# A change to a kernel

A Trainium2 kernel in raw Bass. Each change is traced through the code before it is run; then its result is given, and at the end why.

## The inputs

From the reference program:

~~~python
kernel_name = 'mk_seq_preln_d2_jaxref_r8_2e0dbc'
~~~

The reference program's inputs, by name, type and shape:

~~~text
L0_attn_x: float32 [4, 1024, 128]
L0_attn_Wq: float32 [128, 128]
L0_attn_bq: float32 [128]
L0_attn_Wk: float32 [128, 128]
L0_attn_bk: float32 [128]
L0_attn_Wv: float32 [128, 128]
L0_attn_bv: float32 [128]
L0_attn_Wo: float32 [128, 128]
L0_attn_bo: float32 [128]
L0_ffn_Wr: float32 [128, 8]
L0_ffn_br: float32 [8]
L0_ffn_W1: float32 [8, 128, 128]
L0_ffn_b1: float32 [8, 128]
L0_ffn_W2: float32 [8, 128, 128]
L0_ffn_b2: float32 [8, 128]
L1_attn_Wq: float32 [128, 128]
L1_attn_Wk: float32 [128, 128]
L1_ffn_weight: float32 [128, 128]
L1_ffn_disha: float32 [64, 128]
~~~

## The kernel

This version passes the check below. Parts that the changes do not touch are left out, as marked.

~~~python
from collections import deque
from contextlib import ExitStack
import numpy as np
import concourse.bass as bass
from concourse import mybir
F32 = mybir.dt.float32
BF16 = mybir.dt.bfloat16
U32 = mybir.dt.uint32
ALU = mybir.AluOpType
ACT = mybir.ActivationFunctionType
AX = mybir.AxisListType
P = 128
B, S, D = 4, 1024, 128
H, HD = 16, 8
E, CAP = 8, B * S // 8
TILES = B * S // P
CH = 4
CW = CH * P
# ... lines 19 to 22 left out
KB = S // P
QC = S // CW
# ... lines 25 to 28 left out
AROWS = NPROD * HD + BIASROWS
SROWS = AROWS + MAXROWS
FILL = -3.0e38
# ... lines 32 to 37 left out
def constants():
# ... lines 39 to 53 left out
    after = np.stack([np.where(k > r + 64 * a, FILL, 0.0) for a in range(2)], 1)
    ahead = np.stack([np.where(r + 64 * a > k, FILL, 0.0) for a in range(2)], 1)
    at = np.arange(P) % 32
# ... lines 57 to 60 left out
    return {
# ... lines 62 to 71 left out
        "c_rank": np.tile((E - np.arange(E)).astype(np.float32), (P, 1)),
    }
def attention_units():
    out = []
    for slot, c in enumerate(range(QC - 1, -1, -1)):
        last = CH * (c + 1)
        mixed = [kb for pair in zip(range(last // 2), range(last - 1, last // 2 - 1, -1)) for kb in pair]
# ... lines 79 to 92 left out
UNITS = attention_units()
NU = len(UNITS)
FIRST = [min(u for u in range(NU) if UNITS[u][0] == s) for s in range(QC)]
# ... lines 96 to 101 left out
RING = 3
NPROBS = 4
VGROUP = 1
# ... lines 105 to 110 left out
EARLY_TIME = {"moments": ("dve", 1500), "power": ("pool", 1750), "scales": ("pool", 1000), "normal": ("pool", 800),
# ... lines 112 to 121 left out
def plan():
# ... lines 123 to 130 left out
    head, turn, held = 0, 0, [0] * RING
    exps_done, probs_done, pv_end, o_end, cut_end, rows_end = {}, {}, {}, {}, {}, {}
    order, exps_end, turn_use = [], {}, {}
    while s_todo or a_todo or v_todo or t_todo:
        ways = []
        if s_todo:
            n, u, heads = s_todo[0]
            g, slot = n * NU + u, UNITS[u][0]
            if (n, slot) in rows_end and (g < NPROBS or g - NPROBS in pv_end):
# ... lines 140 to 150 left out
                ready = max([ring_free[i] for i in banks] + [rows_end[n, slot] if u in FIRST else 0])
# ... lines 152 to 156 left out
        if v_todo:
            n, u = v_todo[0]
            if (n, u + VGROUP - 1) in probs_done:
                ready = max(probs_done[n, u + i] for i in range(VGROUP))
                if u in FIRST:
                    ready = max(ready, o_end.get(n * QC + UNITS[u][0] - 1, 0))
# ... lines 163 to 199 left out
        elif kind == "V":
# ... lines 201 to 214 left out
            for name in EARLY_AT.get(tick, []) if 0 <= b < EARLY else []:
                order.append(("E", n, name, b, int(name in EARLY_AT.get(tick - 1, []))))
                engine, time = EARLY_TIME.get(name, (None, 0))
# ... lines 218 to 228 left out
            elif name:
                order.append(("E", n, name, 0, c))
                engine, time = EARLY_TIME[name]
# ... lines 232 to 245 left out
def build(nc, x, Wq, bq, Wk, bk, Wv, bv, Wo, bo, Wr, br, W1, b1, W2, b2, W1q, W1k, Wf, disha, consts, out):
    ctx = ExitStack()
    with ctx:
        def sb(name, shape, dt=F32):
            return ctx.enter_context(nc.sbuf_tensor(name, shape, dt))
        def sem(name):
            return ctx.enter_context(nc.semaphore(name))
        bank2 = [ctx.enter_context(nc.psum_tensor(f"bank2_{i}", [P, 2 * CW], F32)) for i in range(2)]
        ring = ctx.enter_context(nc.psum_tensor("ring", [P, RING * CW], F32))
# ... lines 255 to 265 left out
        ident = sb("ident", [P, P])
# ... lines 267 to 297 left out
        o_in = [sem(f"o_in{b}") for b in range(B)]
# ... lines 299 to 304 left out
        def load_later_weights(queue):
# ... lines 306 to 315 left out
            for dst, src in loads:
                queue.dma_start(dst, src).then_inc(wts_in, 16)
# ... lines 318 to 326 left out
        x_in = [sem(f"x_in{b}") for b in range(B)]
        xres_in, fill_in, slots_clear = sem("xres_in"), sem("fill_in"), sem("slots_clear")
        scale = 1.0 / float(np.sqrt(np.float32(HD)))
# ... lines 330 to 333 left out
        NBUF = H // GH
# ... lines 335 to 337 left out
        parts_out = [sem(f"parts_out{b}") for b in range(B)]
# ... lines 339 to 343 left out
        def load_operands(sp, n):
# ... lines 345 to 347 left out
            for h in range(2):
                rows = slice(64 * h, 64 * h + HD * NPROD)
                for c in range(QC):
                    sp.dma_start(q_op[rows, buf, c, :, :],
                                 q_dram[n, h, :, :, :, CW * c:CW * c + CW].rearrange("j p d s -> (p d) j s")).then_inc(op_in[buf], 16)
# ... lines 353 to 367 left out
        with att:
# ... lines 369 to 371 left out
            mv = asb("mv0", [P, B, KB, 2])
            ve = asb("ve0", [P, B, KB])
            rs = asb("rs0", [P, B, KB])
            nt = asb("nt0", [P, 2, KB])
# ... lines 376 to 394 left out
            def prepare_sync(sp):
# ... lines 396 to 401 left out
                for h in range(2):
                    sp.dma_start(q_op[64 * h + HD * NPROD:64 * h + AROWS, :, :, :, :].rearrange("r n c p f -> r (n c p f)"),
                                 consts["c_qrows"].bitcast(BF16)[h]).then_inc(const_in, 16)
                    sp.dma_start(k_op[64 * h + HD * NPROD:64 * h + SROWS, :, :, :].rearrange("r n p s -> r (n p) s"),
                                 consts["c_krows"].bitcast(BF16).unsqueeze(1)
                                 .to_broadcast([BIASROWS + MAXROWS, 2 * NBUF, S])).then_inc(const_in, 16)
# ... lines 408 to 429 left out
            def load_residuals(sp, s):
                if s == 0:
                    sp.wait_ge(parts_out[B - 1], 16 * NSTORE)
# ... lines 433 to 451 left out
            def prepare_vector(dve):
# ... lines 453 to 457 left out
                def moments(b):
                    dve.wait_ge(x_in[b], 16)
                    for i in range(KB):
                        last = nc.vector.bn_stats(stats[:, b, i, :], xn[:, KB * b + i, :])
                    link(last)
                    for i in range(KB):
                        last = nc.vector.bn_aggr(mv[:, b, i, :], stats[:, b, i, :])
                    link(last)
                    nc.vector.tensor_scalar_add(ve[:, b, :], mv[:, b, :, 1], EPS).then_inc(var_ready, 1)
                def scales(b):
# ... lines 468 to 472 left out
                    nc.vector.scalar_tensor_tensor(nm[:, b, :], mv[:, b, :, 0], -1.0, r,
                                                   ALU.mult, ALU.mult).then_inc(moments_ready, 1)
# ... lines 475 to 481 left out
                def cut(k):
# ... lines 483 to 492 left out
                    for i in range(CH):
                        t = CH * k + i
                        dst = v_all[:, 4 * (t // KB):4 * (t // KB) + 4, t % KB, :, 0:HD]
# ... lines 496 to 540 left out
            def prepare_scalar(act):
                act.dma_start(ident[:, :], consts["c_ident"]).then_inc(w_in, 16)
# ... lines 543 to 550 left out
                nc.scalar.mul(bsc[:, 0:1], bqc[:, :], scale).then_inc(bias_ready, 1)
# ... lines 552 to 558 left out
                def norm_rows(k):
                    b = k // 2
                    act.wait_ge(moments_ready, b + 1)
                    for u in range(CH * k, CH * k + CH):
                        last = nc.scalar.activation(xn[:, u, :], xn[:, u, :], ACT.Identity,
                                                    bias=nm[:, b, u % KB:u % KB + 1],
                                                    scale=rs[:, b, u % KB:u % KB + 1])
                    last.then_inc(xn_by_act, 1)
                take(0)
                for k in range(CHUNKS):
# ... lines 569 to 573 left out
                    for z, ps in enumerate((psQ, psK)):
# ... lines 575 to 580 left out
                        nc.scalar.activation(parts[k // 2][:, z, 0, to], ps[k % 2], ACT.Identity,
                                             bias=bsc[:, z:z + 1], scale=sc).then_inc(hi_ready, 1)
# ... lines 583 to 595 left out
            psS = ring[:, :].rearrange("p (k f) -> p k f", k=RING)
# ... lines 597 to 599 left out
            def _(sp):
                def rows_of_maxima(n, slot):
                    c = QC - 1 - slot
                    sp.wait_ge(ring_read, TURN[n, slot])
                    for h in range(2):
                        for m in range(MAXROWS):
                            r = (h * MAXROWS + m) * 2 * CH
                            dst = q_op[64 * h + AROWS + m:64 * h + AROWS + m + 1, n % NBUF, c, :, :]
# ... lines 608 to 612 left out
                def load_reciprocals(b):
# ... lines 614 to 619 left out
                    sp.dma_start(r["rdb"], rden_dram[b].unsqueeze(0).to_broadcast([HD, H, S])).then_inc(rdb_in, 16)
# ... lines 621 to 660 left out
            def _(pe):
# ... lines 662 to 690 left out
                def turn_maxima(n, slot, use):
                    bank, free, _ = use
                    if free:
                        pe.wait_ge(ring_read, free)
# ... lines 695 to 698 left out
                def scores(n, u, heads, use):
                    slot, c, kb, q0, w, diag = UNITS[u]
                    buf = n % NBUF
                    bank0, free, _ = use
                    if u in FIRST:
                        pe.wait_ge(m_in[slot], 16 * NMIN * (n + 1))
                    if free:
                        pe.wait_ge(ring_read, free)
# ... lines 707 to 734 left out
                for kind, n, *args in ORDER:
# ... lines 736 to 743 left out
                    elif kind == "E" and args[0] == "project":
# ... lines 745 to 747 left out
                        if free:
                            pe.wait_ge(ring_read, free)
# ... lines 750 to 783 left out
            def _(act):
                def exps(n, u, heads, use):
# ... lines 786 to 792 left out
                    dst = probs[:, u % NPROBS, h0:h0 + len(heads), pairs[0]:pairs[-1] + 1, 0:w]
                    nc.scalar.activation(dst, src, ACT.Exp).then_inc(ring_read, 1)
                def maxima_rows(n, slot, use):
# ... lines 796 to 799 left out
                    nc.scalar.copy(mrows[:, slot, :], psS[0:NROW, bank, :].bitcast(BF16)[:, 0:P]).then_inc(ring_read, 1)
# ... lines 801 to 807 left out
                for kind, n, *args in ORDER:
# ... lines 809 to 814 left out
                    elif kind == "E" and args[0] == "project":
                        _, b, c, (bank, _, turn) = args
                        act.wait_ge(ring_fill, turn)
                        nc.scalar.copy(r["st"][:, c, :], psS[:, bank, :]).then_inc(ring_read, 1)
            @block.gpsimd
            def _(pool):
                links = [0]
                def mask(n, u):
                    pool.wait_ge(ring_read, EXPS_END[n, u])
                    tri = probs[:, u % NPROBS, :, :, 0:P].rearrange("p h j q -> p (h j) q")
                    nc.gpsimd.affine_select(out=tri, in_=tri, compare_op=ALU.is_ge, fill=0.0, base=0,
                                            pattern=[[0, GH], [1, P]], channel_multiplier=-1).then_inc(masked, 1)
                def cut_maxima(n, slot):
# ... lines 828 to 831 left out
                    first = neg_max[:, n % 2, slot, 0, :, :, :].rearrange("p h j t -> p h (j t)")
                    hi, mid = mparts[:, slot, :, 0, :], mparts[:, slot, :, 1, :]
                    if slot == 0:
                        pool.wait_ge(low_ready, n + 1)
                        first = low_max[:, n % 2, :, :]
                    nc.gpsimd.tensor_copy(hi, first).then_inc(cut_chain, 1)
                    links[0] += 1
                    pool.wait_ge(cut_chain, links[0])
                    nc.gpsimd.tensor_tensor(mid, first, hi, ALU.subtract).then_inc(cut_ready, 1)
                def add_bias(b, c):
# ... lines 842 to 846 left out
                    nc.gpsimd.tensor_tensor(x1, x1, w["bob"][:, :].unsqueeze(1).to_broadcast([P, CH, D]),
                                            ALU.add).then_inc(xb_ready, 1)
                def divide(b, c):
# ... lines 850 to 852 left out
                    nc.gpsimd.tensor_tensor(ot[:, b, to], ot[:, b, to], r["rdb"][:, to], ALU.mult).then_inc(at_ready, 1)
                def add_projected(c, turn):
# ... lines 855 to 857 left out
                    nc.gpsimd.tensor_tensor(x1, x1, r["st"][:, c, :].rearrange("p (i d) -> p i d", i=CH), ALU.add).then_inc(x1_ready, 1)
# ... lines 859 to 872 left out
                for kind, n, *args in ORDER:
# ... lines 874 to 877 left out
                    elif kind == "E":
# ... lines 879 to 886 left out
                        elif name == "normal":
                            last = nc.gpsimd.tensor_scalar(r["xn2"][:, c, :], rows[:, c, X1:X1 + D], r["mv2"][:, c, 0:1],
                                                           r["nt2"][:, 1, c:c + 1], ALU.subtract, ALU.mult)
                            if c % CH == CH - 1:
                                last.then_inc(xn2_ready, 1)
                        elif name == "bias":
# ... lines 893 to 898 left out
        later_stages(nc, ctx, sb, sem, w, dict(
            rows=rows, ot=ot, den=den, ident=ident, half_pow=half_pow, banks=half + [b0, b1_, b2_, b3],
            wts_in=wts_in, o_in=o_in, xb_ready=xb_ready, rden_ready=rden_ready, n_later=NLATER,
            slots_clear=slots_clear, slots_dram=slots_dram, x1_dram=x1_dram, y_dram=y_dram, router=router, place_counts=place_counts,
# ... lines 903 to 911 stand in the diff
            followers[a].append(i)
    rank = {}
    def height(i):
# ... lines 915 to 933 stand in the diff
    items = {("reciprocal", 0): ("dve", 960, LANDED, []), ("fold", 0): ("dve", 900, 1500, [])}
    group = {k: g for g, ks in enumerate(GROUPS) for k in ks}
    K0 = QC * EARLY
    for k in range(CHUNKS):
        if k >= K0:
            items["rb", k] = ("pe", 1400, 0, [("reciprocal", 0)] + [("divide", k - 1)] * (k > K0))
            items["divide", k] = ("dve", 650, 0, [("rb", k)])
        items["project", k] = ("pe", 1350, 0, [("divide", k)] * (k >= K0) + [("add", k - 4)] * (k >= 4))
        items["add", k] = ("dve", 2300, 0, [("project", k)])
        items["apply", k] = ("act", 1700, 0, [("scales", group[k])])
        items["turned", k] = ("pe", 1250, 0, [("apply", k)] + [("take", k - 2)] * (k >= 2))
        items["columns", k] = ("act", 600, 0, [("turned", k)] + [("logits", k - 2)] * (k >= 2))
        items["logits", k] = ("pe", 1300, 0, [("columns", k)])
        items["take", k] = ("dve", 220, 0, [("logits", k)])
    for g, ks in enumerate(GROUPS):
        items["power", g] = ("pool", 250 + 780 * len(ks), 0, [("add", ks[-1])])
        items["scales", g] = ("dve", 800, 0, [("power", g)])
    for r in range(B):
        items["choose", r] = ("dve", 2000, 0, [("take", QC * r + QC - 1)])
        items["exps", r] = ("act", 280, 0, [("choose", r)])
        items["counts", r] = ("pe", 1200, 0, [("choose", r), ("fold", 0)] + [("place", r - 1)] * (r > 0))
        items["place", r] = ("dve", 2100, 0, [("counts", r), ("exps", r)])
# ... lines 956 to 962 left out
    for _, _, _, after in items.values():
# ... lines 964 to 966 left out
class Router:
# ... lines 968 to 973 left out
    def moments(self, dve, k):
        nc, r, rows = self.nc, self.r, self.rows
        for u in range(CH * k, CH * k + CH):
            last = nc.vector.bn_stats(r["stats2"][:, u, :], rows[:, u, X1:X1 + D])
        self.link(dve, last)
        for u in range(CH * k, CH * k + CH):
            last = nc.vector.bn_aggr(r["mv2"][:, u, :], r["stats2"][:, u, :])
        self.link(dve, last)
        c = slice(CH * k, CH * k + CH)
        nc.vector.tensor_scalar_add(r["ve2"][:, c], r["mv2"][:, c, 1], EPS).then_inc(self.sems["ve2_ready"], 1)
    def choose(self, dve, b):
# ... lines 985 to 992 left out
        self.link(dve, nc.vector.tensor_tensor(hot[:, c, :], hot[:, c, :], w["rank"][:, :].unsqueeze(1).to_broadcast([P, n, E]), ALU.mult))
# ... lines 994 to 996 left out
        if b < EARLY:
            by_expert = hot[:, c, :].rearrange("p u e -> p e u")
            if b == 0:
                self.link(dve, nc.vector.tensor_reduce(seen[:, 1, :], by_expert, AX.X, ALU.add))
            else:
                self.link(dve, nc.vector.tensor_reduce(more, by_expert, AX.X, ALU.add))
                self.link(dve, nc.vector.tensor_tensor(seen[:, b + 1, :], seen[:, b, :], more, ALU.add))
            self.link(dve, nc.vector.tensor_copy(seenb[:, b + 1, :], seen[:, b + 1, :]))
    def place(self, dve, b, counts):
# ... lines 1006 to 1009 left out
        nc.vector.tensor_reduce(col[:, 2, c], ex[:, c, :], AX.X, ALU.add)
        self.link(dve, nc.vector.tensor_tensor(pos[:, c, :], counts, hot[:, c, :], ALU.mult))
        nc.vector.reciprocal(col[:, 3, c], col[:, 2, c])
        self.link(dve, nc.vector.tensor_reduce(col[:, 4, c], pos[:, c, :], AX.X, ALU.add))
        self.link(dve, nc.vector.tensor_scalar(col[:, 5, c], col[:, 4, c], float(CAP), None, ALU.is_lt))
        nc.vector.tensor_tensor(gate[:, c], col[:, 5, c], col[:, 3, c], ALU.mult)
        self.link(dve, nc.vector.tensor_scalar(col[:, 1, c], col[:, 1, c], -float(CAP), float(CAP * E + NOWHERE), ALU.mult, ALU.add))
        self.link(dve, nc.vector.tensor_tensor(col[:, 4, c], col[:, 4, c], col[:, 1, c], ALU.add))
        self.link(dve, nc.vector.scalar_tensor_tensor(col[:, 4, c], col[:, 5, c], -float(NOWHERE), col[:, 4, c], ALU.mult, ALU.add))
        nc.vector.tensor_copy(self.rows[:, c, GATE], gate[:, c])
# ... lines 1020 to 1037 stand in the diff
        shared[k] for k in ("rows", "ot", "den", "ident", "half_pow", "banks", "slots_dram", "x1_dram", "y_dram"))
    wts_in, o_in, xb_ready, rden_ready, n_later, slots_clear = (
        shared[k] for k in ("wts_in", "o_in", "xb_ready", "rden_ready", "n_later", "slots_clear"))
    wo, wr, brb, rank, sel, incl, ones = (w[k] for k in ("wo", "wr", "brb", "rank", "sel", "incl", "ones"))
# ... lines 1042 to 1048 stand in the diff
    router, place_counts = shared["router"], shared["place_counts"]
    back = sb("back", [P, TILES], U32)
    es = rows[:, :, :].rearrange("p (e a) f -> p e a f", a=CH)
    xgt, hid = sb("xgt", [P, 2, CW]), sb("hid", [P, 2, CW])
    yb = sb("yb", [P, 2, CH, D])
    ye = sb("ye", [P, E, CH, D])
    x2 = xn2
    stats, mv = sb("stats1", [P, 2, TILES, 6]), sb("mv1", [P, 2, TILES, 2])
    ve, rs, nt = sb("ve1", [P, 2, TILES]), sb("rs1", [P, 2, TILES]), sb("nt1", [P, 2, 2, TILES])
    XE, DEEP = 4, 2
    xe = sb("xe", [P, XE, CH, D + 4])
# ... lines 1060 to 1066 stand in the diff
    t2_psum, xt2_ready, lg_psum, lg_taken, pos_psum, row_by_dve = (
        sem(n) for n in ("t2_psum", "xt2_ready", "lg_psum", "lg_taken", "pos_psum", "row_by_dve"))
    at_ready, x1_ready, x1_out, ve2_ready, pw2_ready, xn2_ready = (
# ... lines 1070 to 1072 left out
    es_in = [sem(f"es_in{e}") for e in range(E)]
    g_psum, xgt_ready, z_psum, hid_ready, y_psum, yb_ready, ye_ready, y_out = (
        sem(n) for n in ("g_psum", "xgt_ready", "z_psum", "hid_ready", "y_psum", "yb_ready", "ye_ready", "y_out"))
# ... lines 1076 to 1086 stand in the diff
    psProj, psRb, psT2 = banks[0:4], banks[6], banks[4:6]
    psFold = psPos = banks[7]
    psBack = banks[6]
# ... lines 1090 to 1092 left out
    def _(sp):
        for k in range(CHUNKS):
            sp.wait_ge(x1_ready, k + 1)
            sp.dma_start(x1_dram[CW * k:CW * k + CW, :].rearrange("(u p) d -> p u d", p=P),
                         rows[:, CH * k:CH * k + CH, X1:X1 + D]).then_inc(x1_out, 16)
        sp.wait_ge(x1_out, 16 * CHUNKS)
        for j in range(CHUNKS):
# ... lines 1100 to 1103 left out
            for q in range(B):
                src = x1_dram[S * q:S * q + S, :].rearrange("(u t) d -> t u d", t=32)
                sp.dma_start(x2[32 * q:32 * q + 32, CH * j:CH * j + CH, :], src[:, CH * j:CH * j + CH, :]).then_inc(x2_in[j], 16)
        sp.wait_ge(scattered, 16 * TILES)
# ... lines 1108 to 1113 left out
        for j in range(CHUNKS):
            sp.wait_ge(res_ready, j + 1)
            for q in range(B):
                dst = out[q].rearrange("(u t) d -> t u d", t=32)[:, CH * j:CH * j + CH, :]
                sp.dma_start(dst, res[32 * q:32 * q + 32, j % 2, :, :]).then_inc(res_out[j % 2], 16)
        for i in range(2):
            sp.wait_ge(res_out[i], 16 * B * CHUNKS // 2)
    @block.gpsimd
    def _(pool):
# ... lines 1123 to 1127 left out
        def send_rows(u):
            if u < TILES - CH:
                pool.wait_ge(row_ready, u + 1)
            else:
                pool.wait_ge(row_by_dve, u - (TILES - CH) + 1)
# ... lines 1133 to 1135 left out
        def fetch(j):
# ... lines 1137 to 1139 left out
            pool.wait_ge(x2_in[j], 16 * B)
            for u in range(CH * j, CH * j + CH):
                nc.gpsimd.indirect_dma_start(
                    out=x2[:, u, :], out_offset=None, in_=y_dram,
                    in_offset=bass.IndirectOffsetOnAxis(ap=back[:, u:u + 1], axis=0),
                    bounds_check=E * CAP - 1, oob_is_err=False).then_inc(y_in[j], 16)
        def root(z, j):
# ... lines 1147 to 1156 stand in the diff
                power(i)
            elif name == "send":
                send_rows(i)
        for name, j in LAST_ORDER:
            if name == "g":
# ... lines 1162 to 1169 stand in the diff
    def _(dve):
        chain = [0]
        def link(ins):
# ... lines 1173 to 1175 left out
        def divide(k):
            c = k - K0
            dve.wait_ge(rb_psum, c + 1)
            nc.vector.tensor_tensor(at[:, c, :], ot[:, EARLY, CW * c:CW * c + CW], psRb, ALU.mult).then_inc(at_ready, 1)
        def add(k):
# ... lines 1181 to 1184 left out
            nc.vector.tensor_tensor(x1, x1, psProj[k % 4].rearrange("p (i d) -> p i d", i=CH), ALU.add).then_inc(x1_ready, 1)
            dve.wait_ge(x1_ready, k + 1)
            router.moments(dve, k)
        def scales(g):
            c = slice(CH * GROUPS[g][0], CH * GROUPS[g][-1] + CH)
            dve.wait_ge(pw2_ready, g + 1)
            link(nc.vector.scalar_tensor_tensor(nt2[:, 0, c], ve2[:, c], -0.5, rs2[:, c], ALU.mult, ALU.mult))
            link(nc.vector.tensor_tensor(nt2[:, 1, c], nt2[:, 0, c], rs2[:, c], ALU.mult))
            link(nc.vector.scalar_tensor_tensor(rs2[:, c], nt2[:, 1, c], 1.5, rs2[:, c], ALU.add, ALU.mult))
            nc.vector.scalar_tensor_tensor(nt2[:, 2, c], mv2[:, c, 0], -1.0, rs2[:, c],
                                           ALU.mult, ALU.mult).then_inc(scales_ready, 1)
        def take_logits(k):
            dve.wait_ge(lg_psum, k + 1)
            nc.vector.tensor_tensor(lg[:, CH * k:CH * k + CH, :], psT2[k % 2][:, 0:CH * E].rearrange("p (u e) -> p u e", e=E),
                                    brb[:, :].unsqueeze(1).to_broadcast([P, CH, E]), ALU.add).then_inc(lg_taken, 1)
        dve.wait_ge(wts_in, 16 * n_later)
        for name, i in ROUTE_ORDER:
# ... lines 1202 to 1206 left out
            elif name == "add":
                add(i)
# ... lines 1209 to 1215 left out
            elif name == "place":
                dve.wait_ge(pos_psum, i + 1)
                router.place(dve, i, psPos[:, KB * E * i:KB * E * i + KB * E].rearrange("p (u e) -> p u e", e=E))
# ... lines 1219 to 1224 stand in the diff
                for u in range(TILES - CH, TILES):
                    nc.vector.tensor_scalar(rows[:, u, XG:XG + D], xn2[:, u, :], gate[:, u:u + 1], None,
# ... lines 1227 to 1232 stand in the diff
            nc.vector.tensor_tensor(yb[:, e % 2, :, :], psY[e % 2].rearrange("p (a d) -> p a d", a=CH),
                                    b2b[:, e:e + 1, :].to_broadcast([P, CH, D]), ALU.add).then_inc(yb_ready, 1)
            dve.wait_ge(yb_ready, e + 1)
            for a in range(CH):
                last = nc.vector.scalar_tensor_tensor(ye[:, e, a, :], yb[:, e % 2, a, :], es[:, e, a, GATE:GATE + 1],
                                                      es[:, e, a, X1:X1 + D], ALU.mult, ALU.add)
            last.then_inc(ye_ready, 1)
        def moments(z, j):
            c = range(CH * j, CH * j + CH)
            for u in c:
                last = nc.vector.bn_stats(stats[:, z, u, :], x2[:, u, :])
            link(last)
            for u in c:
                last = nc.vector.bn_aggr(mv[:, z, u, :], stats[:, z, u, :])
            link(last)
            t = slice(CH * j, CH * j + CH)
            nc.vector.tensor_scalar_add(ve[:, z, t], mv[:, z, t, 1], EPS).then_inc(ve_ready[z], 1)
        def scales_of(z, j):
            dve.wait_ge(root_ready[z], j + 1)
            c = slice(CH * j, CH * j + CH)
            v, r, t = ve[:, z, c], rs[:, z, c], nt[:, z, 0, c]
# ... lines 1254 to 1260 stand in the diff
                v = psMix[k].rearrange("p (i c) -> p i c", i=2)
                last = nc.vector.reciprocal(inv[:, CH * j + 2 * k:CH * j + 2 * k + 2], v[:, :, D])
            link(last)
            for i in range(CH):
                u = CH * j + i
                c0 = (i % 2) * (CW // 2)
# ... lines 1267 to 1280 stand in the diff
                moments(0, j)
            elif name == "n0":
# ... lines 1283 to 1290 stand in the diff
    def _(pe):
        pe.wait_ge(wts_in, 16 * n_later)
        def reciprocals(k):
            c = k - K0
            if k == K0:
                pe.wait_ge(rden_ready, B)
# ... lines 1297 to 1301 left out
        def project(k):
# ... lines 1303 to 1306 left out
            src = ot[:, k // QC, CW * (k % QC):CW * (k % QC) + CW] if k < K0 else at[:, k - K0, :]
# ... lines 1308 to 1323 left out
        nc.tensor.transpose(psFold[:, P:2 * P], wf[:, :], ident[:, :]).then_inc(fold_psum, 1)
# ... lines 1325 to 1337 left out
                else:
                    pe.wait_ge(slot_ready, i)
                place_counts(i, psPos[:, KB * E * i:KB * E * i + KB * E]).then_inc(pos_psum, 1)
# ... lines 1341 to 1350 stand in the diff
        pe.wait_ge(scattered, 16 * TILES)
        pe.wait_ge(lg_taken, CHUNKS)
        idle_work(psY[1], 6)
        def columns_of(e):
# ... lines 1355 to 1357 left out
            for a in range(CH):
                last = nc.tensor.transpose(psG[e % 2][:, P * a:P * a + P], es[:, e, a, XG:XG + D], ident[:, :])
# ... lines 1360 to 1374 left out
        for e in range(E + 1):
            if e + 1 < E:
                columns_of(e + 1)
            if e < E:
# ... lines 1379 to 1384 stand in the diff
                pe.wait_ge(xt3_ready, j)
            for i in range(CH):
                last = nc.tensor.transpose(psT3[:, P * i:P * i + P], xe[:, j % XE, i, 0:D], ident[:, :])
            last.then_inc(t3_psum, 1)
        def u_of(j):
# ... lines 1390 to 1392 left out
            nc.tensor.matmul(psU, aqk[:, :], xt3[:, j % DEEP, :], start=True, stop=True).then_inc(u_psum, 1)
        def scores(j):
# ... lines 1395 to 1397 left out
            for i in range(CH):
                last = nc.tensor.matmul(psS[:, P * i:P * i + P], xt3[:, j % DEEP, P * i:P * i + P],
                                        ut[:, j % DEEP, P * i:P * i + P], start=True, stop=True)
            last.then_inc(s_psum, 1)
        def mixed(j):
            pe.wait_ge(em_ready, j + 1)
            if j >= 1:
                pe.wait_ge(x3_ready, j)
            for i in range(CH):
                c0 = (i % 2) * (CW // 2)
                last = nc.tensor.matmul(psMix[i // 2][:, c0:c0 + D + 1], ee[:, j % DEEP, i, :], xe[:, j % XE, i, 0:D + 1],
# ... lines 1409 to 1426 stand in the diff
                t3(j)
            elif name == "u":
                u_of(j)
            elif name == "s":
                scores(j)
            elif name == "mixed":
                mixed(j)
            elif name == "t4":
                t4(j)
# ... lines 1436 to 1438 left out
    def _(act):
        def apply(k):
            act.wait_ge(scales_ready, [k in g for g in GROUPS].index(True))
            for u in range(CH * k, CH * k + CH):
                last = nc.scalar.activation(xn2[:, u, :], rows[:, u, X1:X1 + D], ACT.Identity, bias=nt2[:, 2, u:u + 1],
                                            scale=rs2[:, u:u + 1])
# ... lines 1445 to 1470 left out
        def hidden(e):
# ... lines 1472 to 1474 left out
            nc.scalar.activation(hid[:, e % 2, :], psZ[e % 2], ACT.Relu, bias=b1c[:, e:e + 1]).then_inc(hid_ready, 1)
        columns_of(0)
        for e in range(E):
# ... lines 1478 to 1497 stand in the diff
                    act.wait_ge(s_psum, j - DEEP + 1)
                nc.scalar.copy(xt3[:, j % DEEP, :], psT3).then_inc(xt3_ready, 1)
            elif name == "ut":
                act.wait_ge(u_psum, j + 1)
                if j >= DEEP:
                    act.wait_ge(s_psum, j - DEEP + 1)
                nc.scalar.copy(ut[:, j % DEEP, :], psU).then_inc(ut_ready, 1)
            elif name == "te":
                act.wait_ge(s_psum, j + 1)
                if j >= 1:
                    act.wait_ge(ee_ready, j)
                nc.scalar.activation(th[:, :, :].rearrange("p i t -> p (i t)"), psS, ACT.Tanh,
                                     scale=1.0 / float(np.sqrt(np.float32(D)))).then_inc(th_ready, 1)
                act.wait_ge(th_ready, j + 1)
# ... lines 1512 to 1519 stand in the diff
                    act.wait_ge(f_psum, j - DEEP + 1)
                nc.scalar.copy(xt4[:, j % DEEP, :], psT4).then_inc(xt4_ready, 1)
# ... lines 1522 to 1524 left out
def kernel(**inputs):
# ... lines 1526 to 1529 left out
    for name in _INS:
        a = np.ascontiguousarray(inputs[name])
        arrays[f"in_{name}"] = a
        args.append(nc.dram_tensor(f"in_{name}", a.shape, mybir.dt.from_np(a.dtype), kind="ExternalInput").ap())
    for name, a in constants().items():
        arrays[name] = a
        consts[name] = nc.dram_tensor(name, a.shape, mybir.dt.from_np(a.dtype), kind="ExternalInput").ap()
    result = nc.dram_tensor("out_0", (B, S, D), F32, kind="ExternalOutput").ap()
    build(nc, *args, consts, result)
    return _run(nc, [arrays], core_ids=[0]).results[0]["out_0"]
~~~

## The check

Each version is built for the chip and then run in the instruction-level simulator with its race detector on. The run must end, and the outputs must be finite and agree with the reference within bounds. A version can fail by a data race, a semaphore race, a deadlock, NaN or inf, wrong values, a read of memory that it has not written, or a refusal by the build. The simulator fills memory that was never written with NaN and refuses most reads of bytes that still belong to an earlier tile. The race detector takes semaphore waits and drains, with what follows from them, as order. Queue order serves between TensorE's matmuls and transposes, except in the row-tile case below; on another engine it does not order a compute instruction's write after an earlier compute instruction's read, whatever the distance. It also counts as data races, when nothing orders them, two engines on one PSUM bank and 32-partition quadrant, reads included; two matmuls from different row tiles of one tiling mode into one bank and quadrant; and two Pool instructions in which different Q7 cores both read or both write the same 16 partitions, the cores being counted from each operand's start partition. A wait on an engine's compute instruction covers its earlier compute instructions. Most reads of SBUF or PSUM bytes last written under another tensor's name are refused, padding included.

## Change 1, to the kernel above

~~~diff
--- before.py
+++ after.py
@@ -903,9 +903,10 @@
             at_ready=at_ready, x1_ready=x1_ready, x1_out=x1_out, ve2_ready=ve2_ready, pw2_ready=pw2_ready, xn2_ready=xn2_ready,
             lg_ready=lg_ready, ex_ready=ex_ready, hot_ready=hot_ready, slot_ready=slot_ready, row_ready=row_ready,
             scattered=scattered), r, out)
-def list_schedule(items, hop, soon):
+def list_schedule(items, hop, soon, trials=1):
     for i, (_, _, _, after) in items.items():
         after += [(i[0], i[1] - 1)] if (i[0], i[1] - 1) in items else []
+        after[:] = sorted(set(after))
     followers = {i: [] for i in items}
     for i, (_, _, _, after) in items.items():
         for a in after:
@@ -915,19 +916,36 @@
         if i not in rank:
             rank[i] = items[i][1] + max([height(f) + hop for f in followers[i]], default=0)
         return rank[i]
-    free = dict(dve=0.0, act=0.0, pe=0.0, pool=0.0)
-    done, order = {}, []
-    while len(order) < len(items):
-        ways = []
-        for i, (engine, time, at, after) in items.items():
-            if i not in done and all(a in done for a in after):
-                start = max([free[engine], at] + [done[a] + (hop if items[a][0] != engine else 0) for a in after])
-                ways.append((start, i))
-        first = min(ways)[0]
-        start, i = max((w for w in ways if w[0] <= first + soon), key=lambda w: height(w[1]))
-        free[items[i][0]] = done[i] = start + items[i][1]
-        order.append(i)
-    return order
+    for i in items:
+        height(i)
+    rng = np.random.default_rng(1)
+    best, best_order = None, None
+    for trial in range(trials):
+        key = {i: rank[i] + (6000 * rng.standard_normal() if trial else 0.0) for i in items}
+        free = dict(dve=0.0, act=0.0, pe=0.0, pool=0.0, lag=0.0)
+        missing = {i: len(items[i][3]) for i in items}
+        ready = {i: items[i][2] for i in items}
+        ways = [i for i in items if not missing[i]]
+        order, end = [], 0.0
+        while ways:
+            starts = {i: max(ready[i], free[items[i][0]]) for i in ways}
+            first = min(starts.values())
+            i = max((w for w in ways if starts[w] <= first + soon), key=key.get)
+            engine, time = items[i][:2]
+            done = starts[i] + time
+            if engine != "lag":
+                free[engine] = done
+            end = max(end, done)
+            order.append(i)
+            ways.remove(i)
+            for f in followers[i]:
+                missing[f] -= 1
+                ready[f] = max(ready[f], done + (hop if items[f][0] != engine else 0))
+                if not missing[f]:
+                    ways.append(f)
+        if best is None or end < best:
+            best, best_order = end, order
+    return best_order
 GROUPS = [(QC * b, QC * b + 1) for b in range(EARLY)] + [(k,) for k in range(QC * EARLY, CHUNKS)]
 def route_plan():
     LANDED = 10500
@@ -1020,18 +1038,21 @@
         nc.vector.tensor_copy(r["slot"][:, c], col[:, 4, c]).then_inc(sems["slot_ready"], 1)
 def last_plan():
     XE, DEEP = 4, 2
-    STAGES = [("g", "pool", 5200, None), ("m0", "dve", 1450, None), ("p0", "pool", 1050, None), ("n0", "dve", 750, None), ("a0", "act", 1700, ("mixed", XE)), ("t3", "pe", 900, ("x3", 1)),
-              ("x3", "act", 620, ("s", DEEP)), ("u", "pe", 1100, ("ut", 1)), ("ut", "act", 620, ("s", DEEP)), ("s", "pe", 1100, ("te", 1)),
-              ("te", "act", 1260, ("mixed", DEEP)), ("mask", "pool", 1300, None), ("mixed", "pe", 1100, ("mix", 1)),
-              ("mix", "dve", 3000, None), ("p1", "pool", 1050, None), ("n1", "dve", 750, None), ("a1", "act", 1700, ("t4", DEEP)), ("t4", "pe", 900, ("x4", 1)),
-              ("x4", "act", 620, ("f", DEEP)), ("f", "pe", 1100, ("add", 1)), ("add", "dve", 700, None)]
+    STAGES = [("g", "pool", 5200, [], None), ("landed", "lag", 1500, ["g"], None), ("m0", "dve", 1450, ["landed"], None),
+              ("p0", "pool", 1050, ["m0"], None), ("n0", "dve", 700, ["p0"], None), ("a0", "act", 1650, ["n0"], ("mixed", XE)),
+              ("t3", "pe", 900, ["a0"], ("x3", 1)), ("x3", "act", 600, ["t3"], ("s", DEEP)), ("u", "pe", 900, ["x3"], ("ut", 1)),
+              ("ut", "act", 600, ["u"], ("s", DEEP)), ("s", "pe", 1200, ["ut"], ("te", 1)), ("te", "act", 1260, ["s"], ("mixed", DEEP)),
+              ("mask", "dve", 690, ["te"], None), ("mixed", "pe", 1750, ["mask"], ("mix", 1)), ("mix", "dve", 1400, ["mixed"], None),
+              ("m1", "dve", 1500, ["mix"], None), ("p1", "pool", 1050, ["m1"], None), ("n1", "dve", 520, ["p1"], None),
+              ("t4", "pe", 900, ["mix"], ("x4", 1)), ("x4", "act", 600, ["t4"], ("f", DEEP)), ("f", "pe", 1200, ["x4"], ("add", 1)),
+              ("add", "dve", 1400, ["f", "n1"], None)]
     items = {}
     for j in range(CHUNKS):
-        for at, (name, engine, time, held) in enumerate(STAGES):
-            items[name, j] = (engine, time, 0, [(STAGES[at - 1][0], j)] * (at > 0))
+        for name, engine, time, after, held in STAGES:
+            items[name, j] = (engine, time, 0, [(a, j) for a in after])
             if held and j >= held[1]:
                 items[name, j][3].append((held[0], j - held[1]))
-    return list_schedule(items, 150, 150)
+    return list_schedule(items, 180, 150, 1500)
 LAST_ORDER = last_plan()
 def later_stages(nc, ctx, sb, sem, w, shared, r, out):
     rows, ot, den, ident, half_pow, banks, slots_dram, x1_dram, y_dram = (
@@ -1042,7 +1063,7 @@
     samet, w1, w2, b1c, b2b, w1q, w1k, wf, dis = (
         w[k] for k in ("samet", "w1", "w2", "b1c", "b2b", "w1q", "w1k", "wf", "dis"))
     aqk = sb("aqk", [P, D])
-    wft = sb("wft", [P, D])
+    wft, centre, wfc = sb("wft", [P, D]), sb("centre", [P, P]), sb("wfc", [P, D])
     at = sb("at", [P, 2, CW])
     xn2, xt2, mv2, ve2, rs2, nt2, lg, ex, gate, slot, pos = (
         r[k] for k in ("xn2", "xt2", "mv2", "ve2", "rs2", "nt2", "lg", "ex", "gate", "slot", "pos"))
@@ -1060,7 +1081,7 @@
     xt3, ut = sb("xt3", [P, DEEP, CW]), sb("ut", [P, DEEP, CW])
     th, ee = sb("th", [P, CH, P]), sb("ee", [P, DEEP, CH, P])
     inv = sb("inv", [P, TILES])
-    xn4, xt4 = sb("xn4", [P, DEEP, CH, D]), sb("xt4", [P, DEEP, CW])
+    xt4 = sb("xt4", [P, DEEP, CW])
     res = sb("res", [P, 2, CH, D])
     v_chain = sem("v_chain")
     rb_psum, proj_psum, scales_ready = (sem(n) for n in ("rb_psum", "proj_psum", "scales_ready"))
@@ -1076,11 +1097,11 @@
     x2_in, y_in = ([sem(f"{n}{j}") for j in range(CHUNKS)] for n in ("x2_in", "y_in"))
     back_psum, back_ready = sem("back_psum"), sem("back_ready")
     fold_psum, fold_ready = sem("fold_psum"), sem("fold_ready")
-    ve_ready, nt_ready = ([sem(f"{n}{i}") for i in range(2)] for n in ("ve_ready", "nt_ready"))
+    ve_ready, nt_ready = [sem(f"ve_ready{i}") for i in range(2)], sem("nt_ready")
     root_ready = [sem(f"root_ready{i}") for i in range(2)]
     xe_ready, t3_psum, xt3_ready, u_psum, ut_ready = (sem(n) for n in ("xe_ready", "t3_psum", "xt3_ready", "u_psum", "ut_ready"))
     s_psum, th_ready, ee_ready, em_ready, mix_psum, x3_ready = (sem(n) for n in ("s_psum", "th_ready", "ee_ready", "em_ready", "mix_psum", "x3_ready"))
-    xn4_ready, t4_psum, xt4_ready, f_psum, res_ready = (sem(n) for n in ("xn4_ready", "t4_psum", "xt4_ready", "f_psum", "res_ready"))
+    t4_psum, xt4_ready, f_psum, res_ready, wfc_ready = (sem(n) for n in ("t4_psum", "xt4_ready", "f_psum", "res_ready", "wfc_ready"))
     res_out = [sem(f"res_out{i}") for i in range(2)]
     psG, psZ, psY = banks[0:2], banks[2:4], banks[4:6]
     psT3, psU, psS, psMix, psT4, psOut = banks[0], banks[1], banks[2], banks[3:5], banks[5], banks[6]
@@ -1147,10 +1168,6 @@
             pool.wait_ge(ve_ready[z], j + 1)
             c = slice(CH * j, CH * j + CH)
             nc.gpsimd.tensor_tensor(rs[:, z, c], ve[:, z, c], half_pow[:, 0:CH], ALU.pow).then_inc(root_ready[z], 1)
-        def mask(j):
-            pool.wait_ge(ee_ready, j + 1)
-            nc.gpsimd.tensor_tensor(ee[:, j % DEEP], ee[:, j % DEEP], samet[:, :].unsqueeze(1).to_broadcast([P, CH, P]),
-                                    ALU.mult).then_inc(em_ready, 1)
         pool.wait_ge(slots_clear, 16 * E * CAP // (2 * P))
         for name, i in ROUTE_ORDER:
             if name == "power":
@@ -1162,8 +1179,6 @@
                 fetch(j)
             elif name == "p0":
                 root(0, j)
-            elif name == "mask":
-                mask(j)
             elif name == "p1":
                 root(1, j)
     @block.vector
@@ -1219,6 +1234,7 @@
             elif name == "fold":
                 dve.wait_ge(fold_psum, 1)
                 nc.vector.tensor_copy(aqk[:, :], psFold[:, 0:P])
+                nc.vector.tensor_scalar_add(centre[:, :], ident[:, :], -1.0 / D)
                 nc.vector.tensor_tensor(wft[:, :], psFold[:, P:2 * P], dis[:, :], ALU.add).then_inc(fold_ready, 1)
             elif name == "gated_last":
                 dve.wait_ge(slot_ready, B)
@@ -1227,6 +1243,7 @@
                                             ALU.mult).then_inc(row_by_dve, 1)
         dve.wait_ge(back_psum, 1)
         nc.vector.tensor_copy(back[:, :], psBack[:, 0:TILES]).then_inc(back_ready, 1)
+        nc.vector.tensor_copy(wfc[:, :], psBack[:, P:2 * P]).then_inc(wfc_ready, 1)
         nc.vector.memset(xe[:, :, :, D:D + 1], 1.0)
         for e in range(E):
             dve.wait_ge(y_psum, e + 1)
@@ -1254,7 +1271,12 @@
             link(nc.vector.scalar_tensor_tensor(t, v, -0.5, r, ALU.mult, ALU.mult))
             link(nc.vector.tensor_tensor(t, t, r, ALU.mult))
             link(nc.vector.scalar_tensor_tensor(t, t, 1.5, r, ALU.add, ALU.mult))
-            nc.vector.scalar_tensor_tensor(nt[:, z, 1, c], mv[:, z, c, 0], -1.0, t, ALU.mult, ALU.mult).then_inc(nt_ready[z], 1)
+            if z == 0:
+                nc.vector.scalar_tensor_tensor(nt[:, z, 1, c], mv[:, z, c, 0], -1.0, t, ALU.mult, ALU.mult).then_inc(nt_ready, 1)
+        def mask(j):
+            dve.wait_ge(ee_ready, j + 1)
+            nc.vector.tensor_tensor(ee[:, j % DEEP], ee[:, j % DEEP], samet[:, :].unsqueeze(1).to_broadcast([P, CH, P]),
+                                    ALU.mult).then_inc(em_ready, 1)
         def mix(j):
             dve.wait_ge(mix_psum, j + 1)
             for k in range(2):
@@ -1267,14 +1289,15 @@
                 last = nc.vector.scalar_tensor_tensor(x2[:, u, :], psMix[i // 2][:, c0:c0 + D], inv[:, u:u + 1],
                                                       x2[:, u, :], ALU.mult, ALU.add)
             last.then_inc(x3_ready, 1)
-            dve.wait_ge(x3_ready, j + 1)
-            moments(1, j)
         def add_out(j):
             dve.wait_ge(f_psum, j + 1)
             if j >= 2:
                 dve.wait_ge(res_out[j % 2], 16 * B * (j // 2))
-            nc.vector.tensor_tensor(res[:, j % 2, :, :], x2[:, CH * j:CH * j + CH, :],
-                                    psOut.rearrange("p (i d) -> p i d", i=CH), ALU.add).then_inc(res_ready, 1)
+            for i in range(CH):
+                u = CH * j + i
+                last = nc.vector.scalar_tensor_tensor(res[:, j % 2, i, :], psOut[:, P * i:P * i + P], nt[:, 1, 0, u:u + 1],
+                                                      x2[:, u, :], ALU.mult, ALU.add)
+            last.then_inc(res_ready, 1)
         for name, j in LAST_ORDER:
             if name == "m0":
                 dve.wait_ge(y_in[j], 16 * CH)
@@ -1283,8 +1306,13 @@
                 scales_of(0, j)
             elif name == "n1":
                 scales_of(1, j)
+            elif name == "mask":
+                mask(j)
             elif name == "mix":
                 mix(j)
+            elif name == "m1":
+                dve.wait_ge(x3_ready, j + 1)
+                moments(1, j)
             elif name == "add":
                 add_out(j)
     @block.tensor
@@ -1341,10 +1369,10 @@
         pe.wait_ge(slot_ready, B)
         for b in range(B):
             for q in range(B):
-                last = nc.tensor.matmul(psBack[32 * b:32 * b + 32, 0:TILES].rearrange("p (w q) -> p w q", q=B)[:, :, q],
+                nc.tensor.matmul(psBack[32 * b:32 * b + 32, 0:TILES].rearrange("p (w q) -> p w q", q=B)[:, :, q],
                                         ident[:, 32 * q:32 * q + 32], r["col"][:, 4, KB * b:KB * b + KB], start=True, stop=True,
                                         tile_position=(0, 32 * b))
-        last.then_inc(back_psum, 1)
+        nc.tensor.matmul(psBack[:, P:2 * P], centre[:, :], wft[:, :], start=True, stop=True).then_inc(back_psum, 1)
         def idle_work(bank, n):
             for _ in range(n):
                 nc.tensor.matmul(bank[:, CW // 2:], ident[:, :], sel[:, 0:2, :].rearrange("p c m -> p (c m)"), start=True, stop=True)
@@ -1379,6 +1407,9 @@
                 expert_in(e)
             if e >= 1:
                 expert_out(e - 1)
+        idle_work(psS, 18)
+        pe.wait_ge(y_in[0], 16 * CH)
+        idle_work(psS, 6)
         def t3(j):
             pe.wait_ge(xe_ready, j + 1)
             if j >= 1:
@@ -1409,18 +1440,20 @@
                                         start=True, stop=True)
             last.then_inc(mix_psum, 1)
         def t4(j):
-            pe.wait_ge(xn4_ready, j + 1)
+            pe.wait_ge(x3_ready, j + 1)
             if j >= 1:
                 pe.wait_ge(xt4_ready, j)
             for i in range(CH):
-                last = nc.tensor.transpose(psT4[:, P * i:P * i + P], xn4[:, j % DEEP, i, :], ident[:, :])
+                last = nc.tensor.transpose(psT4[:, P * i:P * i + P], x2[:, CH * j + i, :], ident[:, :])
             last.then_inc(t4_psum, 1)
         def f(j):
             pe.wait_ge(xt4_ready, j + 1)
-            if j >= 1:
+            if j == 0:
+                pe.wait_ge(wfc_ready, 1)
+            else:
                 pe.wait_ge(res_ready, j)
             for i in range(CH):
-                last = nc.tensor.matmul(psOut[:, P * i:P * i + P], xt4[:, j % DEEP, P * i:P * i + P], wft[:, :], start=True, stop=True)
+                last = nc.tensor.matmul(psOut[:, P * i:P * i + P], xt4[:, j % DEEP, P * i:P * i + P], wfc[:, :], start=True, stop=True)
             last.then_inc(f_psum, 1)
         for name, j in LAST_ORDER:
             if name == "t3":
@@ -1478,20 +1511,18 @@
             if e + 1 < E:
                 columns_of(e + 1)
             hidden(e)
-        def apply_of(z, j):
-            act.wait_ge(nt_ready[z], j + 1)
-            if z == 0 and j >= XE:
+        def apply_of(j):
+            act.wait_ge(nt_ready, j + 1)
+            if j >= XE:
                 act.wait_ge(mix_psum, j - XE + 1)
-            if z == 1 and j >= DEEP:
-                act.wait_ge(t4_psum, j - DEEP + 1)
             for i in range(CH):
                 u = CH * j + i
-                dst = xe[:, j % XE, i, 0:D] if z == 0 else xn4[:, j % DEEP, i, :]
-                last = nc.scalar.activation(dst, x2[:, u, :], ACT.Identity, bias=nt[:, z, 1, u:u + 1], scale=nt[:, z, 0, u:u + 1])
-            last.then_inc(xe_ready if z == 0 else xn4_ready, 1)
+                last = nc.scalar.activation(xe[:, j % XE, i, 0:D], x2[:, u, :], ACT.Identity, bias=nt[:, 0, 1, u:u + 1],
+                                            scale=nt[:, 0, 0, u:u + 1])
+            last.then_inc(xe_ready, 1)
         for name, j in LAST_ORDER:
             if name == "a0":
-                apply_of(0, j)
+                apply_of(j)
             elif name == "x3":
                 act.wait_ge(t3_psum, j + 1)
                 if j >= DEEP:
@@ -1512,8 +1543,6 @@
                 if j >= DEEP:
                     act.wait_ge(mix_psum, j - DEEP + 1)
                 nc.scalar.activation(ee[:, j % DEEP, :, :], th[:, :, :], ACT.Exp).then_inc(ee_ready, 1)
-            elif name == "a1":
-                apply_of(1, j)
             elif name == "x4":
                 act.wait_ge(t4_psum, j + 1)
                 if j >= DEEP:
~~~

### Trace

1. The hunks, in order.
- `list_schedule`: build-time Python; random trials, a `lag` engine, de-duplicated `after`.
- `last_plan`: `mask` moves to dve, `m1` splits from `mix`, `a1` goes, `t4` follows `mix`, `add` follows `f` and `n1`.
- SBUF: `centre`, `wfc` added, `xn4` removed.
- Semaphores: `nt_ready` becomes single, `xn4_ready` goes, `wfc_ready` added.
- Pool: `mask` and its dispatch removed.
- DVE: write of `centre`; copy `psBack[:, P:2 * P]` to `wfc`; last line of `scales_of` only for `z == 0`; `mask`; `mix` loses its wait and `moments(1, j)`; `add_out` reads `psOut`, `nt[:, 1, 0]`, `x2`; dispatch of `mask`, `m1`.
- PE: `back_psum` moves to a new matmul into `psBack` (banks[6]); `idle_work(psS, ...)` around a `y_in[0]` wait; `t4` reads `x2`; `f` uses `wfc`.
- ACT: `apply_of(j)` for z = 0 only; `a1` removed.

2. Scheduler. Every order is topological: an item enters `ways` only when `missing` is 0. The `lag` key exists in `free`. All four engines walk the same `LAST_ORDER`, so a cycle needs a wait that points forward in it. Waits against edges: `mask` on `te`; `t4(j)` on `mix(j)` and `x4(j-1)` (held); `f(j)` on `x4(j)` and `add(j-1)` (held); `m1` on `mix`; `te(j)` on `mixed(j-2)` (held). `x4(j)` waits on `f(j-2)`, also held. `add_out(2)` waits `res_out[0] >= 64`, issued after `res_ready >= 1`. The new `y_in[0]` wait needs `fetch(0)`; its first lines (1137 to 1139) are left out, and it can depend only on PE work issued earlier or on expert output. No forward wait appears.

3. `centre`. It is written before `wft` on DVE, and `fold_ready` rides on the `wft` instruction, which covers it. Does PE see it before the new matmul? PE has passed `pe.wait_ge(slot_ready, B)`. `slot_ready` reaches 4 at the end of `place(3)` on DVE. `counts` lists `("fold", 0)` as predecessor and `place` follows `counts`, so `fold` precedes `place(3)` in the DVE stream and the wait covers both operands. `ident` is read by PE in the `psFold` transpose behind `fold_psum`, which DVE waits on.

4. The new matmul in banks[6]. It writes columns 128 to 255, all 128 partitions; the small matmuls wrote columns 0 to 31. Its `start=True` clears written bits and leaves data, per the Trainium skill, "PSUM — Partial Sum Buffer", and nothing accumulates there afterwards. The small ones have K = 128 at `tile_position=(0, 32 * b)`: column tiles, row tile 0, so queue order serves. Matmuls complete in program order, so `back_psum` covers all 17.

5. DVE reads banks[6] twice after `back_psum >= 1`: the `back` copy, then the `wfc` copy. The next PE writer of banks[6] is `f(0)` through `psOut`; `psG`, `psZ`, `psY` are banks 0 to 5. `f(0)` waits `wfc_ready >= 1`, which closes both the bank and the read of `wfc`.

6. `idle_work(psS, 18)`. `psS` is banks[2], which is `psZ[0]`, read last by `hidden(6)` on ACT. It is issued after `expert_out(7)`, whose body is left out; it consumes `hid` of expert 7, signalled by `hid_ready`, and a wait there covers `hidden(6)`. The writes go to columns 256 to 511; `scores(0)` follows in PE order, and ACT reads `psS` only after `s_psum >= 1`. `psZ[1]` and `psY` are other banks. No printed line conflicts.

7. `mask` on DVE. It waits `ee_ready >= j + 1`, works in place on `ee[:, j % 2]`, and `mixed(j)` waits `em_ready >= j + 1`. Reuse: `te(2)` writes `ee[:, 0]` after `mix_psum >= 1`, which follows `mixed(0)`, which follows `mask(0)`. `samet` is a later weight, and DVE has passed `wts_in >= 16 * n_later`. Both inputs start at partition 0.

8. `t4(j)` reads `x2[:, 4j..4j+3]` after `x3_ready >= j + 1`. `moments(1, j)` and `add_out(j)` only read `x2`, and nothing writes those tiles after `mix(j)`. `psT4` reuse: `xt4_ready >= j`. The removed `xn4_ready` and `t4_psum` waits in `apply_of` guarded only `xn4`.

9. The removed `dve.wait_ge(x3_ready, j + 1)` in `mix`. It returns ahead of `moments(1, j)` under `m1`. `inv` columns differ per j. `psMix` reuse is held by `mixed(j)` waiting `x3_ready >= j`. `add_out(j)` reads `x2` after `f_psum >= j + 1`, which follows `xt4_ready`, `t4_psum`, `x3_ready`.

10. `add_out` reads `nt[:, 1, 0, u]` as a pointer scalar, written by the third line of `scales_of(1, j)` on the same engine. The Trainium skill, "VectorE: DVE Perf Modes", warns that such a read needs a semaphore. That line is wrapped in `link(...)`; the body (1173 to 1175) is left out, and it is used between each dependent pair in `scales_of`, so its wait follows the increment. `n1` precedes `add` by the edge `["f", "n1"]`. For j = 0 the columns are 0 to 3, for j = 3 12 to 15, for j = 7 28 to 31. One PSUM input only, at banks[6], free of PE until `res_ready >= j + 1`.

11. `res` reuse. j = 2 waits `res_out[0] >= 64`, j = 7 waits `res_out[1] >= 192`; each chunk issues 4 DMAs of 16. The DMAs of chunk j are issued only after `res_ready >= j + 1`, so no later DMA fills the count. `res_ready` rides on the last of four writes.

12. Values. Before: `x2 + xn4 @ wft` with `xn4 = (x2 - mean) * t`. Now `centre = I - 1/128`, symmetric, so `wfc = centre.T @ wft = centre @ wft`, and `x2 @ wfc = (x2 - mean) @ wft` per row. `psOut` has tokens on partitions (lhsT is `xt4`, the transposed tile), so the per-partition `t` applies to the right rows. All fp32; the results agree up to rounding.

13. The new `y_in[0]` wait on PE is for 64 = 4 DMAs of 16, the full count, the value DVE also waits for. `nt_ready` is raised once per j in order, matching `apply_of(j)`. Bank aliases at the start of the last stage (`psT4` on `psY[1]`, `psMix` on banks 3 and 4) are reached through `xe_ready`, after DVE's expert loop. SBUF shrinks: 1 KiB added, 4 KiB removed per partition.

14. Weighing. The new scheduler also reorders ties in `ROUTE_ORDER`, whose dispatch is partly left out; the printed edges there are unchanged. No printed line yields a fault. The riskiest new accesses are the matmul reading `centre` and `wft`, closed by `pe.wait_ge(slot_ready, B)`, and the scalar read of `nt[:, 1, 0]`, closed by the third `link` in `scales_of`. The idle matmuls on banks[2] rest on a wait in `expert_out`. The version is expected to pass, with a data race as the remaining risk.

Verdict before the run: it passes the check (chance of passing: 77 in 100).

### Result

The version passed the check. It also gave the right result on a Trainium2 chip.

## Why change 1 passed

A near version failed with a semaphore race:

~~~text
SemaphoreRace: PE (I-10232) waits for semaphore $209 y_in0 >= 16, which can be met by Pool (I-8989) (incremented it to 16) and also by Pool (I-8998) (incremented it to 64): on hardware the wait may pass after either.
~~~

From that version to this one:

~~~diff
--- before.py
+++ after.py
@@ -1408,7 +1408,7 @@
             if e >= 1:
                 expert_out(e - 1)
-        for n in range(1, CH + 1):
-            pe.wait_ge(y_in[0], 16 * n)
-            idle_work(psT4, 4)
+        idle_work(psS, 18)
+        pe.wait_ge(y_in[0], 16 * CH)
+        idle_work(psS, 6)
         def t3(j):
             pe.wait_ge(xe_ready, j + 1)
~~~

The fragile place is the new PE wait on `y_in[0]`. `fetch(0)` issues `CH` = 4 indirect DMAs from the Pool queue, each with `.then_inc(y_in[j], 16)`, and no wait stands between them in the printed loop. The line `pe.wait_ge(y_in[0], 16 * CH)` waits for 64, which is reached only when all four have completed.

The near version waited for `16 * n`, n = 1 to 4: 16, 32, 48, 64. The message names the first: PE (I-10232) waits for `y_in0 >= 16`, which Pool (I-8989) or Pool (I-8998) can meet, likely the first and last gather. The message shows the rule: a wait is refused when an increment that it did not count can also meet it and is ordered neither after the wait nor after the increments that it counted. The Trainium skill, "DMA: Bandwidth & Descriptors", agrees: with DMAs in flight on one semaphore, a later DMA's completions can fill a partial count. Those partial waits paced `idle_work`, whose printed inputs are `ident` and `sel`, so harm on a chip is unlikely (not run).

Three other new accesses are ordered by printed lines: `pe.wait_ge(slot_ready, B)` covers `centre` and `wft`; `pe.wait_ge(wfc_ready, 1)` in `f(0)` covers `wfc` and the reuse of `banks[6]`; `pe.wait_ge(x3_ready, j + 1)` covers the read of `x2` in `t4`.

The trace in hindsight. The forecast was right. Step 13 decided it: the `y_in[0]` wait is 64, the full count of 4 DMAs. Step 14 did not rank that wait among the risks, though it is where the near version failed. Step 8 misplaces one wait: the removed `pe.wait_ge(xn4_ready, j + 1)` stood in `t4`, not in `apply_of`. Four steps rested on left-out lines: step 2 on the start of `fetch`, step 6 on `expert_out` waiting for `hid_ready`, step 7 on `samet` being among the later weights, step 10 on the body of `link`; step 14 also named the unprinted `ROUTE_ORDER` dispatch. The pass settles these for the race detector: no deadlock, no conflict on `banks[2]`, no unordered read of `nt[:, 1, 0]`. The chip run confirms the algebra of step 12.

To carry over. When a change adds a wait on a semaphore that several in-flight DMAs increment, count those DMAs and check that the wait is for the whole total (here 16 times their number), unless the increments left out are ordered after the wait or after the increments that it counted, even where the wait only paces filler matmuls.
